# A change to a kernel

A Trainium2 kernel in raw Bass. Each change is traced through the code before it is run; then its result is given, and at the end why.

## The inputs

From the reference program:

~~~python
kernel_name = 'mk_prb_d1_jaxref_r4_4adf6a'
~~~

The reference program's inputs, by name, type and shape:

~~~text
L0_attn_x: float32 [1, 2048, 512]
L0_attn_x_q: float32 [1, 1, 512]
L0_attn_x_k: float32 [1, 1, 512]
L0_attn_x_v: float32 [1, 1, 512]
L0_attn_Wq: float32 [512, 512]
L0_attn_Wk: float32 [512, 512]
L0_attn_Wv: float32 [512, 512]
L0_attn_emb0: float32 [1, 1, 512]
L0_attn_emb1: float32 [1, 1, 512]
L0_ffn_Wr: float32 [64, 512]
L0_ffn_router_bias: float32 [64]
L0_ffn_affinity: float32 [64, 4]
L0_ffn_te_W1: float32 [256, 512]
L0_ffn_te_b1: float32 [256]
L0_ffn_te_W2: float32 [4, 256]
L0_ffn_te_b2: float32 [4]
L0_ffn_Wg: float32 [64, 512, 128]
L0_ffn_Wu: float32 [64, 512, 128]
L0_ffn_Wd: float32 [64, 128, 512]
L0_ffn_Sg: float32 [2, 512, 512]
L0_ffn_Su: float32 [2, 512, 512]
L0_ffn_Sd: float32 [2, 512, 512]
~~~

## The kernel

This version passes the check below. Parts that the changes do not touch are left out, as marked.

~~~python
from contextlib import ExitStack, contextmanager
import concourse.bass as bass
from concourse import mybir
ALU = mybir.AluOpType
ACT = mybir.ActivationFunctionType
AX_X = mybir.AxisListType.X
F32 = mybir.dt.float32
F32R = mybir.dt.float32r
BF16 = mybir.dt.bfloat16
F16 = mybir.dt.float16
I32 = mybir.dt.int32
U32 = mybir.dt.uint32
P = 128
N = 2048
D = 512
DC = D // P
NT = N // P
CH = 512
NCH = N // CH
TPC = CH // P
H = 8
DH = D // H
VW = DH + 1
E = 64
K = 4
F = 128
NS = 8
SLOTS = NT * NS
SCORES_FREE, PROBS_FREE, SUMS_FREE, ROWS_FREE = 2, 4, 2, 2
LIST_SHARE = [[5] * DC, [5] * DC, [8, 8, 8, 0]]
assert sum(map(sum, LIST_SHARE)) == K * NT
WCOLS = DC * 2 * F + D
EPS = 1e-5
THRESHOLD = 0.001
MASKED = -64.0
ND = 4
assert (K * N + E * (P - 1)) // P <= SLOTS <= P
ROW_E0, ROW_E1, ROW_AFF, ROW_RB, ROW_B2 = 0, D, 2 * D, 2 * D + ND * E, 2 * D + ND * E + E
ROW_COLS = ROW_B2 + ND
COL_XQ, COL_XK, COL_XV, COL_B1 = 0, DC, 2 * DC, 3 * DC
COL_COLS = COL_B1 + 2
def at_least(eng, sem, value):
    if not (isinstance(value, int) and value <= 0):
        eng.wait_ge(sem, value)
class Own:
    def __init__(self, eng, sem):
        self.eng, self.sem, self.base, self.n = eng, sem, 0, 0
    def mark(self, ins):
        ins.then_inc(self.sem, 1)
        self.n += 1
    def wait(self):
        self.eng.wait_ge(self.sem, self.base + self.n)
    def step(self, ins):
        self.mark(ins)
        self.wait()
    @contextmanager
    def loop(self, trips, per_trip, first=0):
        outer = self.base + self.n
        with self.eng.Fori(first, first + trips) as i:
            self.base, self.n = outer - first * per_trip + i * per_trip, 0
            yield i
            assert self.n == per_trip, self.n
        self.base, self.n = outer + trips * per_trip, 0
def list_share(m, n):
    share = [LIST_SHARE[m][j] for m in range(3) for j in range(DC)]
    first = sum(share[:m * DC + n])
    return range(first, first + share[m * DC + n])
def slot_steps(step, loop):
    for f in range(NS + 1):
        step(0, f, 0)
    with loop(NT - 2) as i:
        for f in range(1, NS + 1):
            step(i * NS, f, i)
    for f in range(1, NS):
        step((NT - 1) * NS, f, NT - 1)
def build(nc, x, wqkv, cols, rows, wr, te1, te2, wshared, wexperts, out):
    with ExitStack() as ctx:
        def sb(name, shape, dt=F32, phase=ctx):
            return phase.enter_context(nc.sbuf_tensor(name, shape, dt))
        def sem(name):
            return ctx.enter_context(nc.semaphore(name))
        xn_dram = nc.dram_tensor("xn_dram", [N, D], F32, kind="Internal").ap()
        part_dram = nc.dram_tensor("part_dram", [NT, P, D], F32, kind="Internal").ap()
        y_dram = nc.dram_tensor("y_dram", [SLOTS * P, D], F32, kind="Internal").ap()
        xT_dram = nc.dram_tensor("xT_dram", [NT, P, DC, P], F32, kind="Internal").ap()
        q_dram = nc.dram_tensor("q_dram", [D, N], BF16, kind="Internal").ap()
        k_dram = nc.dram_tensor("k_dram", [D, N], BF16, kind="Internal").ap()
        v_dram = nc.dram_tensor("v_dram", [H, P, NT, VW], F32, kind="Internal").ap()
# ... lines 89 to 97 left out
        before = sb("before", [P, P], BF16)
# ... lines 99 to 128 left out
        psum = ctx.enter_context(nc.psum_tensor("psum", [P, 8, CH], F32))
        with ExitStack() as front:
            reg_b = sb("reg_b", [P, NT * D], phase=front)
            reg_c = sb("reg_c", [P, 4608], phase=front)
            XW = N + 8
            xnT = sb("xnT", [P, DC, XW], phase=front)
            w_r = [sb(f"w_r{m}", [P, 2, DC, D], F32R, front) for m in range(3)]
            mix_r = [sb(f"mix_r{b}", [P, 2, DC, CH], F32R, front) for b in range(2)]
            mraw = [sb(f"mraw{b}", [P, DC, CH], phase=front) for b in range(2)]
            bits = [sb("qbits", [P, DC, CH], BF16, front), sb("kbits", [P, DC, CH], BF16, front)]
            vals = sb("vals", [P, H, TPC, VW], phase=front)
        with ExitStack() as early:
# ... lines 141 to 144 left out
            wk_raw = sb("wk_raw", [P, DC, D], phase=early)
        w_raw = [mraw[1], wk_raw, wv_raw]
        with ExitStack() as early:
            for name, shape, dt in (("reg_b__", [P, NT * D], F32), ("reg_c__", [P, 4608], F32), ("xnT__", [P, DC, XW], F32),
# ... lines 149 to 186 left out
            vraw = sb("vraw", [P, 2, NT, VW], phase=end)
            pf = sb("pf", [P, 4, 2, CH], phase=end)
            ph = sb("ph", [P, 4, 2, CH], F32R, end)
            pl = sb("pl", [P, 4, 2, CH], F32R, end)
            v_r = [sb(f"v_r{hh}", [P, 2, NT, VW], F32R, end) for hh in range(2)]
            osb = sb("osb", [VW, 2, CH], phase=end)
            xo = sb("xo", [P, TPC, DH], phase=end)
            rden = sb("rden", [P, TPC], phase=end)
            acc = sb("acc", [P, NT, D], phase=end)
            yrows = sb("yrows", [P, K, D], phase=end)
            ysum = sb("ysum", [P, 2, D], phase=end)
        def gate_up(w, c):
            return w[:, c * 2 * F:(c + 1) * 2 * F]
        def down(w):
            return w[:, DC * 2 * F:WCOLS]
        UP, DOWN, ALL = slice(0, DC * 2 * F), slice(DC * 2 * F, WCOLS), slice(0, WCOLS)
        def as_f32(ap):
            return ap.bitcast(F32)
        x_in = [sem(f"x_in{g}") for g in range(NCH)]
        rows_in, cols_in, te_in, wr_in = sem("rows_in"), sem("cols_in"), sem("te_in"), sem("wr_in")
        w_in = [sem(f"w_in{m}") for m in range(3)]
        dve_own, act_own, pool_own = sem("dve_own"), sem("act_own"), sem("pool_own")
        consts = sem("consts")
        var_eps, rstd_ok, xn_ok, xn_out = sem("var_eps"), sem("rstd_ok"), sem("xn_ok"), sem("xn_out")
        xT_ps, xT_ok, xm_ok = sem("xT_ps"), sem("xT_ok"), sem("xm_ok")
        lg_ps, h1_ps, h1_ok, h1b_ok, z_ps, z_ok, z_exp = (sem(n) for n in (
            "lg_ps", "h1_ps", "h1_ok", "h1b_ok", "z_ps", "z_ok", "z_exp"))
        lg_shift, lg_exp, onehot_ok, rank_ps, count_ps = (sem(n) for n in (
            "lg_shift", "lg_exp", "onehot_ok", "rank_ps", "count_ps"))
        pair_ok, list_ps, eid_ok, eid_ps, idx_ok, eidrow_ok, route_read = (sem(n) for n in (
            "pair_ok", "list_ps", "eid_ok", "eid_ps", "idx_ok", "eidrow_ok", "route_read"))
        qk_read = sem("qk_read")
        xx_ok = sem("xx_ok")
        mixed, mix_high, mix_low = sem("mixed"), sem("mix_high"), sem("mix_low")
        w_high, w_low = [sem(f"w_high{m}") for m in range(3)], [sem(f"w_low{m}") for m in range(3)]
        ones_ok, te2_in = sem("ones_ok"), sem("te2_in")
        scale_ok, v_scaled = sem("scale_ok"), [sem("v_scaled0"), sem("v_scaled1")]
        proj_ps, bits_read, v_read = sem("proj_ps"), sem("bits_read"), sem("v_read")
        sw_in = [sem(f"sw_in{b}") for b in range(2)]
        ew_in = [sem(f"ew_in{r}") for r in range(4)]
        xg_in = [sem(f"xg_in{r}") for r in range(4)]
        bits_ok, bits_out, v_out = sem("bits_ok"), sem("bits_out"), sem("v_out")
        xT_out, xtile_in, gt_ps = sem("xT_out"), sem("xtile_in"), sem("gt_ps")
        x_high, x_low, st_high, st_low = sem("x_high"), sem("x_low"), sem("st_high"), sem("st_low")
        eup_exp, eup_low, edn_high, edn_low = sem("eup_exp"), sem("eup_low"), sem("edn_high"), sem("edn_low")
        sw_high, sw_low = sem("sw_high"), sem("sw_low")
        gu_ps, silu_ok, h_ok, hT_ps, hT_high, hT_low = ([sem(f"{n}_moe"), sem(f"{n}_shared")] for n in (
            "gu_ps", "silu_ok", "h_ok", "hT_ps", "hT_high", "hT_low"))
        y_ps, y_ok, y_out = sem("y_ps"), sem("y_ok"), [sem("y_out0"), sem("y_out1")]
        sh_ps, part_ok, part_out, xt_in = sem("sh_ps"), sem("part_ok"), sem("part_out"), sem("xt_in")
        sh_read = sem("sh_read")
        head_in = [sem("head_in0"), sem("head_in1")]
        acc_in, combined = [sem(f"acc_in{c}") for c in range(NCH)], sem("combined")
        v_high, v_low = [sem("v_high0"), sem("v_high1")], [sem("v_low0"), sem("v_low1")]
        yrows_in, rows_added = sem("yrows_in"), sem("rows_added")
        s_ps, p_exp, p_low, pv_ps, oT_ok, o_ps, o_read, unit_ok, fin_out = (sem(n) for n in (
            "s_ps", "p_exp", "p_low", "pv_ps", "oT_ok", "o_ps", "o_read", "unit_ok", "fin_out"))
        block = ctx.enter_context(nc.Block())
        chunks = list(range(NCH))[::-1]
        units = [(hh, c) for hh in range(2) for c in chunks]
        pairs = [(v, p) for v, (_, c) in enumerate(units) for p in range(2 * (c + 1))]
        NU, NP = len(units), len(pairs)
        first_pair = [min(n for n, (w, _) in enumerate(pairs) if w == v) for v in range(NU)]
        def last_of(v):
            return first_pair[v] + 2 * (units[v][1] + 1)
        def later(steps, v):
            n = last_of(v) + steps
            return n % NP, n >= NP
        SUMS, BACK, ADD = 3, 3, 6
        AHEAD = 3
        ROW_STEPS = (12, 22, 31, 37)
        VALUES_STEPS = (34, 14)
        LEAD = ADD + 1
        def rounds(part, loop):
            part(0, 0, LEAD, None)
            with loop(H // 2 - 1) as m:
                part(m, LEAD, NP, None)
                part(m + 1, 0, LEAD, m)
            part(H // 2 - 1, LEAD, NP, None)
        def low_and_high(n):
            return n % 3 == 2
        def first_column(c, p):
            return CH // 2 if p == 2 * c + 1 else 0
        @block.sync
        def _(sp):
# ... lines 272 to 280 left out
            for m in range(1, 3):
                sp.dma_start(w_raw[m][:, :, :], wqkv[m]).then_inc(w_in[m], 16)
            sp.dma_start(rows_sb[:, :], rows.to_broadcast([P, ROW_COLS])).then_inc(rows_in, 16)
            xnv = xn_dram.rearrange("(t p) d -> p t d", p=P)
            for g in range(NCH):
                sp.wait_ge(xn_ok, (g + 1) * TPC)
                sp.dma_start(xnv[:, g * TPC:(g + 1) * TPC, :], xs[:, g * TPC:(g + 1) * TPC, :]).then_inc(xn_out, 16)
            sp.wait_ge(w_low[1], 1)
            sp.dma_start(te1_sb, te1).then_inc(te_in, 16)
            def load_expert(s, r):
                e = sp.value_load(eid_row[0:1, bass.ds(s, 1)], min_val=0, max_val=E - 1)
                sp.dma_start(eraw[:, r, :], wexperts[bass.ds(e, 1)].rearrange("a p n -> p (a n)")).then_inc(ew_in[r], 16)
            def load_shared(u):
                sp.dma_start(sraw[:, u % 2 * WCOLS:(u % 2 + 1) * WCOLS], wshared[u]).then_inc(sw_in[u % 2], 16)
            def store_bits(c):
                t = slice(c * CH, (c + 1) * CH)
                sp.wait_ge(bits_ok, (c + 1) * 2 * DC)
                for m, d in ((0, q_dram), (1, k_dram)):
                    sp.dma_start(d.rearrange("(c p) n -> p c n", p=P)[:, :, t], bits[m][:, :, :]).then_inc(bits_out, 16)
            def store_values(c):
                sp.wait_ge(v_read, (c + 1) * TPC)
                sp.wait_ge(ones_ok, 1)
                sp.dma_start(v_dram.rearrange("h p t v -> p h t v")[:, :, c * TPC:(c + 1) * TPC],
                             vals[:, :, :, :]).then_inc(v_out, 16)
            for t in range(NT):
                sp.wait_ge(xT_ok, t + 1)
                sp.dma_start(xT_dram[t], xnT[:, :, 1 + t * P:1 + (t + 1) * P]).then_inc(xT_out, 16)
            for c in range(NCH - 1):
                store_bits(c)
                store_values(c)
            sp.wait_ge(xT_out, 16 * NT)
            sp.wait_ge(eidrow_ok, 1)
            sp.wait_ge(route_read, 1)
            sp.wait_ge(mixed, 3 * NCH)
            for s in range(4):
                load_expert(s, s)
            for u in range(2):
                load_shared(u)
            sp.dma_start(xtile[:, :, :], xT_dram[0]).then_inc(xtile_in, 16)
            store_bits(NCH - 1)
            sp.wait_ge(proj_ps, NCH * 3 * DC)
            sp.dma_start(xt[:, :], x[0:P, :]).then_inc(xt_in, 16)
            def load_head(m, hh):
                h = m * 2 + hh
                for dst, d in ((queries, q_dram), (keys, k_dram)):
                    sp.dma_start(dst[:, hh, :], d.rearrange("(h r) n -> h r n", r=DH)[bass.ds(h, 1)].rearrange(
                        "a r n -> r (a n)")).then_inc(head_in[hh], 16)
                sp.dma_start(vraw[:, hh].rearrange("p t v -> p (t v)"), v_dram[bass.ds(h, 1)].rearrange(
                    "a p t v -> p (a t v)")).then_inc(head_in[hh], 16)
            def step(base, f, i):
                s = base + f
                if isinstance(s, int) and s + 2 < NS:
                    sp.wait_ge(sw_low, s + 1)
                    load_shared(s + 2)
                if isinstance(s, int) and s == 1:
                    store_values(NCH - 1)
                if f == 0:
                    return
                if isinstance(s, int) and s == SLOTS - 1:
                    sp.wait_ge(edn_low, SLOTS)
                    sp.wait_ge(eup_low, SLOTS)
                    sp.wait_ge(bits_out, 16 * 2 * NCH)
                    sp.wait_ge(v_out, 16 * NCH)
                    load_head(0, 0)
                    load_head(0, 1)
                sp.wait_ge(y_ok, s)
                sp.dma_start(y_slots[bass.ds(s - 1, 1)].rearrange("a p d -> p (a d)"), ysb[:, (f - 1) % 2, :]).then_inc(
                    y_out[(f - 1) % 2], 16)
                if not isinstance(s, int) or s + 3 < SLOTS:
                    sp.wait_ge(edn_low, s)
                    load_expert(s + 3, (f + 3) % 4)
                if f == 2 and not (isinstance(i, int) and i == NT - 1):
                    sp.wait_ge(st_low, i + 1)
                    sp.dma_start(xtile[:, :, :], xT_dram[bass.ds(i + 1, 1)].rearrange("a p c n -> p (a c) n")).then_inc(xtile_in, 16)
                if f == NS:
                    sp.wait_ge(part_ok, i + 1)
                    sp.dma_start(part_dram[bass.ds(i, 1)].rearrange("a p d -> p (a d)"), psh[:, :]).then_inc(part_out, 16)
                    sp.dma_start(xt[:, :], x[bass.ds((i + 1) * P, P), :]).then_inc(xt_in, 16)
# ... lines 359 to 369 left out
                             part_dram[c * TPC:(c + 1) * TPC].rearrange("t p d -> p t d")).then_inc(acc_in[c], 16)
            with sp.Fori(0, H // 2 - 1) as m:
                for hh in range(2):
                    sp.wait_ge(pv_ps, m * NP + (last_of(NCH * hh + NCH - 1) + PROBS_FREE))
                    load_head(m + 1, hh)
            ov = out.rearrange("(t p) d -> p t d", p=P)
            for heads, units_done in ((slice(0, (H - 1) * DH), H // 2 * NU - 2 * NCH), (slice((H - 1) * DH, D), H // 2 * NU - NCH)):
                for n, c in enumerate(chunks):
                    tiles = slice(c * TPC, (c + 1) * TPC)
                    sp.wait_ge(rows_added, (n + 1) * TPC + ROWS_FREE)
                    sp.wait_ge(unit_ok, units_done + n + 1)
                    sp.dma_start(ov[:, tiles, heads], acc[:, tiles, heads]).then_inc(fin_out, 16)
            sp.wait_ge(fin_out, 16 * 2 * NCH)
        @block.gpsimd
        def _(pool):
            own = Own(pool, pool_own)
            own.mark(pool.memset(ident[:, :], 0.0))
            own.mark(pool.memset(ones_b[:, :], 1.0))
            own.mark(pool.memset(before[:, :], 1.0))
            own.mark(pool.memset(mhalf[:, :], -0.5))
            own.mark(pool.memset(xnT[:, :, 0:1], 0.0))
            own.mark(pool.memset(ones_e[:, :], 1.0))
            own.mark(pool.iota(iota_e[:, :], [[1, E]], base=0, channel_multiplier=0, allow_small_or_imprecise_dtypes=True))
            own.mark(pool.iota(iota_s[:, :], [[1, P]], base=0, channel_multiplier=0, allow_small_or_imprecise_dtypes=True))
            own.mark(pool.iota(tok_i[:, :], [[P, NT]], base=0, channel_multiplier=1, allow_small_or_imprecise_dtypes=True))
            own.step(pool.iota(part_i[:, :], [[0, 1]], base=0, channel_multiplier=1, allow_small_or_imprecise_dtypes=True))
            own.step(pool.affine_select(out=ident[:, :], in_=ident[:, :], compare_op=ALU.not_equal, fill=1.0, base=0,
                                        pattern=[[-1, P]], channel_multiplier=1))
            own.step(pool.affine_select(out=before[:, :], in_=before[:, :], compare_op=ALU.is_gt, fill=0.0, base=0,
                                        pattern=[[1, P]], channel_multiplier=-1))
            pool.tensor_scalar(masked_b[:, :], ident[:, :], MASKED, None, ALU.mult).then_inc(consts, 1)
            def differences(c):
                pool.wait_ge(xT_ok, (c + 1) * TPC)
                at_least(pool, mixed, 3 * c)
                pool.tensor_tensor(xx, xnT[:, :, c * CH:c * CH + CH], xnT[:, :, c * CH + 1:c * CH + CH + 1],
                                   ALU.subtract).then_inc(xx_ok, 1)
            def weights_low(m):
                pool.wait_ge(w_high[m], 1)
                pool.tensor_tensor(w_r[m][:, 1], w_raw[m][:, :, :], as_f32(w_r[m][:, 0]), ALU.subtract).then_inc(w_low[m], 1)
            def input_low(g):
                pool.wait_ge(mix_high, g + 1)
                pool.tensor_tensor(mix_r[g % 2][:, 1], mraw[g % 2][:, :, :], as_f32(mix_r[g % 2][:, 0]),
                                   ALU.subtract).then_inc(mix_low, 1)
            def values_input(c):
                g = 3 * c + 2
                pool.wait_ge(xx_ok, c + 1)
                pool.wait_ge(mix_low, g - 1)
                own.step(pool.tensor_tensor(mraw[g % 2][:, :, :], xx, cols_sb[:, COL_XV:COL_XV + DC].unsqueeze(2).to_broadcast([P, DC, CH]),
                                            ALU.mult))
                pool.tensor_tensor(mraw[g % 2][:, :, :], mraw[g % 2][:, :, :], xnT[:, :, c * CH + 1:c * CH + CH + 1],
                                   ALU.add).then_inc(mixed, 1)
            for g in range(NCH):
                if g == NCH - 1:
                    differences(0)
                pool.wait_ge(var_eps, g + 1)
                t = slice(g * TPC, (g + 1) * TPC)
                pool.tensor_tensor(rstd[:, t], mv[:, t, 1], mhalf[:, :], ALU.pow).then_inc(rstd_ok, 1)
            weights_low(0)
            pool.wait_ge(cols_in, 16)
            for c in range(NCH):
                input_low(3 * c)
                if c == 0:
                    weights_low(1)
                input_low(3 * c + 1)
                values_input(c)
                if c == 0:
                    pool.wait_ge(h1_ps, 1)
                    pool.memset(vals[:, :, :, :].rearrange("p h t v -> p (h t) v")[:, :, DH:VW], 1.0).then_inc(ones_ok, 1)
                    pool.wait_ge(rows_in, 16)
                    pool.tensor_tensor(rows_sb[:, ROW_E1:ROW_E1 + D], rows_sb[:, ROW_E1:ROW_E1 + D],
                                       rows_sb[:, ROW_E0:ROW_E0 + D], ALU.subtract).then_inc(scale_ok, 1)
                input_low(3 * c + 2)
                if c + 1 < NCH:
                    differences(c + 1)
            def gather(s, r):
                own.step(pool.tensor_copy(idx_now[:, r:r + 1], idx[:, bass.ds(s, 1)]))
                pool.nop(nofuse=True)
                pool.indirect_dma_start(out=xg[:, r, :], out_offset=None, in_=xn_dram,
                                        in_offset=bass.IndirectOffsetOnAxis(ap=idx_now[:, r:r + 1], axis=0)).then_inc(
                    xg_in[r], 16)
            pool.wait_ge(xn_out, 16 * NCH)
            pool.wait_ge(idx_ok, 1)
            pool.wait_ge(route_read, 1)
            for s in range(4):
                gather(s, s)
            def step(base, f, i):
                s = base + f
                if f and (not isinstance(s, int) or s + 3 < SLOTS):
                    pool.wait_ge(gt_ps, s)
                    gather(s + 3, (f + 3) % 4)
            slot_steps(step, lambda n: own.loop(n, NS, 1))
            def scale_values(m, hh):
                pool.wait_ge(head_in[hh], m * 48 + 48)
                v = vraw[:, hh, :, 0:DH]
                pool.tensor_tensor(v, v, rows_sb[:, bass.ds(m * (2 * DH) + (ROW_E1 + hh * DH), DH)].unsqueeze(1).to_broadcast([P, NT, DH]),
                                   ALU.mult).then_inc(v_scaled[hh], 1)
            pool.wait_ge(scale_ok, 1)
            scale_values(0, 0)
            pool.wait_ge(y_out[0], 16 * SLOTS // 2)
            pool.wait_ge(y_out[1], 16 * SLOTS // 2)
            pool.wait_ge(part_out, 16 * NT)
            pool.wait_ge(sh_ps, SLOTS)
            pool.nop(nofuse=True).then_inc(combined, 1)
            def experts_sums(m, more):
                for q in range(TPC):
                    if q == 1:
                        scale_values(m, 1)
                    if q == 3 and more:
                        scale_values(m + 1, 0)
                    tile = m * -TPC + (NT - TPC + q)
                    own.step(pool.tensor_copy(idx_now[:, 0:K], sloti[:, bass.ds(tile, 1), :].rearrange("p t k -> p (t k)")))
                    pool.wait_ge(combined, m * TPC + (q + 1))
                    pool.nop(nofuse=True)
                    for k in range(K):
                        pool.indirect_dma_start(
                            out=yrows[:, k, :], out_offset=None, in_=y_dram,
                            in_offset=bass.IndirectOffsetOnAxis(ap=idx_now[:, k:k + 1], axis=0)).then_inc(yrows_in, 16)
                    pool.wait_ge(yrows_in, m * (16 * K * TPC) + 16 * K * (q + 1))
                    pool.wait_ge(rows_added, m * TPC + (q + 1))
                    w = wgt[:, :, bass.ds(tile, 1)].to_broadcast([P, K, D])
                    own.step(pool.tensor_tensor(yrows[:, :, :], yrows[:, :, :], w, ALU.mult))
                    own.step(pool.tensor_tensor(yrows[:, 0:2, :], yrows[:, 0:2, :], yrows[:, 2:4, :], ALU.add))
                    pool.tensor_tensor(ysum[:, q % 2], yrows[:, 0, :], yrows[:, 1, :], ALU.add).then_inc(combined, 1)
            with own.loop(H // 2 - 1, TPC * 3) as m:
                experts_sums(m, True)
            experts_sums(H // 2 - 1, False)
        @block.scalar
        def _(act):
            own = Own(act, act_own)
            def weights_high(m, d):
                act.wait_ge(w_in[m], 16)
                return act.activation(w_r[m][:, 0, d], w_raw[m][:, d], ACT.Copy)
            for t in range(NT):
                act.wait_ge(xT_ps, t + 1)
                act.activation(xnT[:, :, 1 + t * P:1 + (t + 1) * P], psum[:, t % 2, :].rearrange("p (c n) -> p c n", c=DC),
                               ACT.Copy).then_inc(xT_ok, 1)
                if t >= TPC:
                    m, d = divmod(t - TPC, DC)
                    ins = weights_high(m, d)
                    if d == DC - 1:
                        ins.then_inc(w_high[m], 1)
            def input_high(g):
                act.wait_ge(mixed, g + 1)
                at_least(act, proj_ps, (g - 1) * DC)
                act.activation(mix_r[g % 2][:, 0], mraw[g % 2][:, :, :], ACT.Copy).then_inc(mix_high, 1)
            def values(c, tiles=range(TPC)):
                for t in tiles:
                    u = c * 3 * DC + 2 * DC + t
                    act.wait_ge(proj_ps, u + 1)
                    at_least(act, v_out, 16 * c)
                    act.activation(vals[:, :, t, 0:DH],
                                   psum[:, u % 4, :].rearrange("p (h v) -> p h v", h=H), ACT.Sigmoid).then_inc(v_read, 1)
            def projected(c, m):
                for n in range(DC):
                    j, u = (c * 2 + m) * DC + n, (c * 3 + m) * DC + n
                    act.wait_ge(proj_ps, u + 1)
                    at_least(act, bits_read, j - 1)
                    act.activation(qk[:, j % 2], psum[:, u % 4, :], ACT.Copy).then_inc(qk_read, 1)
            input_high(0)
            input_high(1)
            projected(0, 0)
            input_high(2)
            act.wait_ge(h1_ps, 1)
            act.wait_ge(cols_in, 16)
            for j in range(2):
                g = act.activation(h1[:, j:j + 1], psum[:, 6, j:j + 1], ACT.Gelu, bias=cols_sb[:, COL_B1 + j:COL_B1 + j + 1],
                                   scale=1.0 / N)
            g.then_inc(h1_ok, 1)
            projected(0, 1)
            input_high(3)
            values(0, [0, 1])
            act.wait_ge(z_ok, 1)
            act.activation(td[:, 4:8], td[:, 0:4], ACT.Exp, bias=td[:, 8:9], accum_out=td[:, 9:10]).then_inc(z_exp, 1)
            values(0, [2, 3])
            input_high(4)
            act.wait_ge(lg_shift, 1)
            act.activation(ex, ex, ACT.Exp).then_inc(lg_exp, 1)
            for c in range(1, NCH - 1):
                projected(c, 0)
                input_high(3 * c + 2)
                projected(c, 1)
                input_high(3 * c + 3)
                values(c)
                input_high(3 * c + 4)
            projected(NCH - 1, 0)
            input_high(3 * NCH - 1)
            projected(NCH - 1, 1)
            def expert_high(s, f, cols, done, used):
                act.wait_ge(ew_in[f % 4], 16 * (s // 4 + 1) if isinstance(s, int) else (s - f % 4) * 4 + 16)
                at_least(act, used, s - 1)
                act.activation(ew_r[f % 2][:, 0, cols], eraw[:, f % 4, cols], ACT.Copy).then_inc(done, 1)
            def shared_high(u):
                act.wait_ge(sw_in[u % 2], 16 * (u // 2 + 1))
                if u == NS - 1:
                    act.wait_ge(bits_out, 16 * 2 * NCH)
                    act.wait_ge(v_out, 16 * NCH)
                act.activation(sw_r[:, u, 0], sraw[:, u % 2 * WCOLS:(u % 2 + 1) * WCOLS], ACT.Copy).then_inc(sw_high, 1)
            def tokens_high(s, f):
                act.wait_ge(gt_ps, s + 1)
                at_least(act, gu_ps[0], s - 1)
                act.activation(xT_r[:, f % 2, 0], psum[:, 0, :].rearrange("p (c n) -> p c n", c=DC), ACT.Copy).then_inc(x_high, 1)
            def tile_high(i):
                act.wait_ge(xtile_in, i * 16 + 16)
                at_least(act, gu_ps[1], i * NS)
                act.activation(xst_r[:, 0], xtile[:, :, :], ACT.Copy).then_inc(st_high, 1)
            def silu(kind, s):
                act.wait_ge(gu_ps[kind], s + 1)
                at_least(act, h_ok[kind], s)
                act.activation(sg[:, kind], psum[:, 1 + kind, 0:F], ACT.Silu).then_inc(silu_ok[kind], 1)
            def hidden_high(kind, s):
                act.wait_ge(hT_ps[kind], s + 1)
                at_least(act, y_ps if kind == 0 else sh_ps, s)
                act.activation(h_r[:, kind, 0], psum[:, 3 + kind, 0:P], ACT.Copy).then_inc(hT_high[kind], 1)
            def rows_out(y, f):
                act.wait_ge(y_ps, y + 1)
                at_least(act, y_out[f % 2], 16 * (y // 2) if isinstance(y, int) else (y - f % 2) * 8)
                act.activation(ysb[:, f % 2], psum[:, 5 + f % 2, :], ACT.Copy).then_inc(y_ok, 1)
            act.wait_ge(bits_ok, NCH * 2 * DC)
            act.wait_ge(idx_ok, 1)
            act.wait_ge(mixed, 3 * NCH)
            expert_high(0, 0, UP, eup_exp, gu_ps[0])
            expert_high(0, 0, DOWN, edn_high, y_ps)
            values(NCH - 1)
            act.wait_ge(proj_ps, NCH * 3 * DC)
            tile_high(0)
            shared_high(0)
            tokens_high(0, 0)
            def step(base, f, i):
                s = base + f
                more = not isinstance(s, int) or s + 1 < SLOTS
                if more:
                    expert_high(s + 1, f + 1, UP, eup_exp, gu_ps[0])
                silu(0, s)
                if f:
                    hidden_high(1, s - 1)
                if more:
                    tokens_high(s + 1, f + 1)
                if f:
                    rows_out(s - 1, f - 1)
                if more:
                    expert_high(s + 1, f + 1, DOWN, edn_high, y_ps)
                if isinstance(s, int) and s + 1 < NS:
                    shared_high(s + 1)
                silu(1, s)
                hidden_high(0, s)
                if f == NS - 1 and more:
                    tile_high(i + 1)
            slot_steps(step, lambda n: act.Fori(1, 1 + n))
            act.activation(td[:, 0:1], td[:, 9:10], ACT.Exp)
            hidden_high(1, SLOTS - 1)
            rows_out(SLOTS - 1, SLOTS - 1)
            act.wait_ge(edn_low, SLOTS)
            act.wait_ge(eup_low, SLOTS)
# ... lines 623 to 627 left out
            def values_high(m, hh):
                act.wait_ge(v_scaled[hh], m + 1)
                act.activation(v_r[hh][:, 0], vraw[:, hh], ACT.Copy).then_inc(v_high[hh], 1)
            act.nop(nofuse=True).then_inc(p_exp, SCORES_FREE)
            act.nop(nofuse=True).then_inc(oT_ok, SUMS_FREE)
            def sums_out(m, v):
                act.wait_ge(pv_ps, m * NP + (last_of(v) + PROBS_FREE))
                act.wait_ge(o_ps, m * NU + (v + 1))
                act.activation(osb[:, v % 2], psum[0:VW, 4 + v % 2, :], ACT.Copy).then_inc(oT_ok, 1)
            def part(m, a, b, old):
                for n in range(a, b):
# ... lines 639 to 642 left out
                    scores = psum[:, 2 * (n % 2):2 * (n % 2) + 2, o:CH]
                    ins = act.activation(pf[:, n % 4, :, o:CH], scores, ACT.Exp, scale=4.0)
                    if not low_and_high(n):
                        ins = act.activation(ph[:, n % 4, :, o:CH], scores, ACT.Exp, scale=4.0)
                    ins.then_inc(p_exp, 1)
                    if n == 0 and isinstance(m, int):
                        values_high(0, 0)
# ... lines 650 to 669 left out
        def _(pe):
            pe.wait_ge(consts, 1)
            for t in range(NT + 2):
                if t < NT:
                    pe.wait_ge(xn_ok, t + 1)
                    at_least(pe, xT_ok, t - 1)
                    for d in range(DC):
                        mm = pe.transpose(psum[:, t % 2, d * P:(d + 1) * P], xs[:, t, d * P:(d + 1) * P], ident[:, :])
# ... lines 678 to 686 left out
            def in_parts(dst, lhs, rhs, first, last):
                for n, (a, b) in enumerate(((1, 0), (0, 1), (0, 0))):
                    mm = pe.matmul(dst, lhs[a], rhs[b], start=first and n == 0, stop=last and n == 2)
                return mm
            def project(c, m, after=lambda n: None):
                g = 3 * c + m
                pe.wait_ge(w_low[m], 1)
                pe.wait_ge(mix_low, g + 1)
                for n in range(DC):
                    u = g * DC + n
                    if u >= 4:
                        v = u - 4
                        vc, vr = v // (3 * DC), v % (3 * DC)
                        if vr < 2 * DC:
                            pe.wait_ge(qk_read, vc * 2 * DC + vr + 1)
                        else:
                            pe.wait_ge(v_read, vc * TPC + vr - 2 * DC + 1)
                    for d in range(DC):
                        w, x = [w_r[m][:, a, d, :] for a in range(2)], [mix_r[g % 2][:, a, d, :] for a in range(2)]
                        part = slice(n * P, (n + 1) * P)
                        lhs, rhs = ([a[:, part] for a in w], x) if m < 2 else ([a[:, part] for a in x], w)
                        mm = in_parts(psum[:, u % 4, :], lhs, rhs, d == 0, d == DC - 1)
                    mm.then_inc(proj_ps, 1)
                    after(n)
            project(0, 0)
# ... lines 712 to 728 left out
            for m, w in ((0, before), (1, ones_b)):
                for b in range(2):
                    for k in range(K):
                        mm = pe.matmul(psum[:, 4 + 2 * m + b, :], w[:, :], oh[:, k, b * 8:(b + 1) * 8, :].rearrange("p t e -> p (t e)"),
                                       start=k == 0, stop=k == K - 1)
                mm.then_inc(count_ps if m else rank_ps, 1)
            project(1, 2)
            for m in range(3):
# ... lines 737 to 739 left out
            def listed(m, n):
                for j in list_share(m, n):
                    pe.wait_ge(pair_ok, j + 1)
                    pe.matmul(psum[:, 4, 0:P], list_a[:, j % 8, :], list_b[:, j % 8, :], start=j == 0,
                              stop=j == K * NT - 1).then_inc(list_ps, 1)
            for m in range(3):
                project(3, m, lambda n: listed(m, n))
            def transpose_tokens(s, f):
                pe.wait_ge(xg_in[f % 4], 16 * (s // 4 + 1) if isinstance(s, int) else (s - f % 4) * 4 + 16)
                at_least(pe, x_low, s)
                for d in range(DC):
                    mm = pe.transpose(psum[:, 0, d * P:(d + 1) * P], xg[:, f % 4, d * P:(d + 1) * P], ident[:, :])
                mm.then_inc(gt_ps, 1)
            def up(kind, s, lhs, w):
                at_least(pe, h_ok[kind], s)
                for d in range(DC):
                    mm = in_parts(psum[:, 1 + kind, 0:2 * F], [lhs[:, a, d, :] for a in range(2)],
                                  [gate_up(w[:, b], d) for b in range(2)], d == 0, d == DC - 1)
                mm.then_inc(gu_ps[kind], 1)
            def transpose_hidden(kind, s):
                pe.wait_ge(h_ok[kind], s + 1)
                at_least(pe, hT_low[kind], s)
                pe.transpose(psum[:, 3 + kind, 0:P], hb[:, kind, :], ident[:, :]).then_inc(hT_ps[kind], 1)
            def down_expert(y, f):
                pe.wait_ge(edn_low, y + 1)
                pe.wait_ge(hT_low[0], y + 1)
                at_least(pe, y_ok, y - 1)
                w = ew_r[f % 2]
                in_parts(psum[:, 5 + f % 2, :], [h_r[:, 0, a, :] for a in range(2)], [down(w[:, b]) for b in range(2)],
                         True, True).then_inc(y_ps, 1)
            def down_shared(y, f, tile):
                pe.wait_ge(hT_low[1], y + 1)
                u = f % NS
                if u == 0:
                    at_least(pe, sh_read, tile)
                in_parts(psum[:, 7, :], [h_r[:, 1, a, :] for a in range(2)], [down(sw_r[:, u, b]) for b in range(2)],
                         u == 0, u == NS - 1).then_inc(sh_ps, 1)
# ... lines 777 to 781 left out
            def step(base, f, i):
                s = base + f
                pe.wait_ge(x_low, s + 1)
                pe.wait_ge(eup_low, s + 1)
                up(0, s, xT_r[:, f % 2], ew_r[f % 2])
                if f:
                    down_expert(s - 1, f - 1)
                    transpose_hidden(1, s - 1)
                u = f % NS
                tile = i if f < NS else i + 1
                if not isinstance(s, int) or s + 1 < SLOTS:
                    transpose_tokens(s + 1, f + 1)
                if u == 0:
                    pe.wait_ge(st_low, tile + 1)
                if isinstance(s, int) and s < NS:
                    pe.wait_ge(sw_low, s + 1)
                up(1, s, xst_r, sw_r[:, u])
                if f:
                    down_shared(s - 1, f - 1, i)
                transpose_hidden(0, s)
# ... lines 802 to 841 left out
            def back(m, v):
                pe.wait_ge(oT_ok, m * NU + (v + 1 + SUMS_FREE))
                pe.wait_ge(o_read, m * NU + (v + 1))
                for t in range(TPC):
                    mm = pe.transpose(psum[:, 6 + v % 2, t * VW:(t + 1) * VW], osb[:, v % 2, t * P:(t + 1) * P], ident[0:VW, 0:VW])
                mm.then_inc(o_ps, 1)
            def part(m, a, b, old):
                for n in range(a, b):
                    if n + AHEAD < NP:
                        scores(m, n + AHEAD)
                    elif not (isinstance(m, int) and m == H // 2 - 1):
                        scores(m + 1, n + AHEAD - NP)
                    weighted(m, n)
                    for v in range(NU):
                        if later(BACK, v) == (n, False):
                            back(m, v)
                        if later(BACK, v) == (n, True) and old is not None:
                            back(old, v)
            for n in range(AHEAD):
                scores(0, n)
            rounds(part, lambda trips: pe.Fori(0, trips))
            for v in range(NU):
                if later(BACK, v)[1]:
                    back(H // 2 - 1, v)
        @block.vector
        def _(dve):
            own = Own(dve, dve_own)
            for g in range(NCH):
                dve.wait_ge(x_in[g], 16)
                for t in range(g * TPC, (g + 1) * TPC):
                    own.mark(dve.bn_stats(stats[:, t, :], xs[:, t, :]))
                own.wait()
                for t in range(g * TPC, (g + 1) * TPC):
                    own.mark(dve.bn_aggr(mv[:, t, :], stats[:, t, :]))
                own.wait()
                v = mv[:, g * TPC:(g + 1) * TPC, 1]
                dve.tensor_scalar(v, v, EPS, None, ALU.add).then_inc(var_eps, 1)
                if g:
                    normalise(dve, g - 1, rstd_ok, xn_ok, xs, mv, rstd)
            normalise(dve, NCH - 1, rstd_ok, xn_ok, xs, mv, rstd)
            def shift_mix(m, c):
                g = 3 * c + m
                dve.wait_ge(xx_ok, c + 1)
                at_least(dve, mix_low, g - 1)
                if g == 1:
                    dve.wait_ge(w_low[0], 1)
                for d in range(DC):
                    ins = dve.scalar_tensor_tensor(mraw[g % 2][:, d], xx[:, d], cols_sb[:, m * DC + d:m * DC + d + 1],
                                                   xnT[:, d, c * CH + 1:(c + 1) * CH + 1], ALU.mult, ALU.add)
                ins.then_inc(mixed, 1)
            def trigger(m, c, after=lambda n: None):
                for n in range(DC):
                    j = (c * 2 + m) * DC + n
                    dve.wait_ge(qk_read, j + 1)
                    own.mark(dve.tensor_scalar(low, qk[:, j % 2], THRESHOLD, 0.5, ALU.is_gt, ALU.subtract))
                    dve.tensor_scalar(high, qk[:, j % 2], -THRESHOLD, 0.5, ALU.is_ge, ALU.subtract).then_inc(bits_read, 1)
                    dve.wait_ge(bits_read, j + 1)
                    own.wait()
                    at_least(dve, bits_out, 16 * 2 * c)
                    dve.tensor_tensor_scan(bits[m][:, n, :], high, low, bits[m][:, n, CH - 1:CH] if c else -0.5,
                                           ALU.min, ALU.max).then_inc(bits_ok, 1)
                    dve.wait_ge(bits_ok, j + 1)
                    after(n)
            dve.wait_ge(cols_in, 16)
            shift_mix(0, 0)
            shift_mix(1, 0)
            for g in range(NCH):
                dve.wait_ge(xT_ok, (g + 1) * TPC)
                own.mark(dve.tensor_reduce(xm[:, g, :], xnT[:, :, 1 + g * CH:1 + (g + 1) * CH], AX_X, ALU.add))
            own.wait()
            own.step(dve.tensor_tensor(xm[:, 0:2, :], xm[:, 0:2, :], xm[:, 2:4, :], ALU.add))
            dve.tensor_tensor(xm[:, 0, :], xm[:, 0, :], xm[:, 1, :], ALU.add).then_inc(xm_ok, 1)
            dve.wait_ge(w_high[2], 1)
            dve.tensor_tensor(w_r[2][:, 1], w_raw[2][:, :, :], as_f32(w_r[2][:, 0]), ALU.subtract).then_inc(w_low[2], 1)
            dve.wait_ge(w_low[2], 1)
            trigger(0, 0)
            dve.wait_ge(h1_ok, 1)
            for j in range(2):
                ins = dve.tensor_copy(h1b[:, j, :], h1[:, j:j + 1].to_broadcast([P, P]))
            ins.then_inc(h1b_ok, 1)
            shift_mix(0, 1)
            trigger(1, 0)
            shift_mix(1, 1)
# ... lines 925 to 951 left out
            for k in range(K):
                ins = dve.tensor_tensor(oh[:, k], iota_e[:, :].unsqueeze(1).to_broadcast([P, NT, E]),
                                        topf[:, :, k:k + 1].to_broadcast([P, NT, E]), ALU.is_equal)
            ins.then_inc(onehot_ok, 1)
            for m in range(2):
                trigger(m, 1)
# ... lines 958 to 970 left out
            def pair(n):
                t, k = n // K, n % K
                at_least(dve, list_ps, n - 7)
                dve.tensor_scalar(list_a[:, n % 8, :], iota_s[:, :], lof[:, k, t:t + 1], None, ALU.is_equal)
                dve.tensor_scalar(list_b[:, n % 8, :], iota_s[:, :], hif[:, k, t:t + 1], tok_i[:, t:t + 1],
                                  ALU.is_equal, ALU.mult).then_inc(pair_ok, 1)
# ... lines 977 to 1008 left out
            def pairs_of(m, n):
                for j in list_share(m, n):
                    pair(j)
# ... lines 1012 to 1018 left out
            def expert_low(s, f, cols, high, done):
                dve.wait_ge(high, s + 1)
                dve.tensor_tensor(ew_r[f % 2][:, 1, cols], eraw[:, f % 4, cols], as_f32(ew_r[f % 2][:, 0, cols]),
                                  ALU.subtract).then_inc(done, 1)
            def shared_low(u):
                dve.wait_ge(sw_high, u + 1)
                dve.tensor_tensor(sw_r[:, u, 1], sraw[:, u % 2 * WCOLS:(u % 2 + 1) * WCOLS], as_f32(sw_r[:, u, 0]),
                                  ALU.subtract).then_inc(sw_low, 1)
            def tokens_low(s, f):
                dve.wait_ge(x_high, s + 1)
                dve.tensor_tensor(xT_r[:, f % 2, 1], psum[:, 0, :].rearrange("p (c n) -> p c n", c=DC),
                                  as_f32(xT_r[:, f % 2, 0]), ALU.subtract).then_inc(x_low, 1)
            def tile_low(i):
                dve.wait_ge(st_high, i + 1)
                dve.tensor_tensor(xst_r[:, 1], xtile[:, :, :], as_f32(xst_r[:, 0]),
                                  ALU.subtract).then_inc(st_low, 1)
            def hidden(kind, s):
                dve.wait_ge(silu_ok[kind], s + 1)
                at_least(dve, hT_ps[kind], s)
                dve.tensor_tensor(hb[:, kind], psum[:, 1 + kind, F:2 * F], sg[:, kind], ALU.mult).then_inc(h_ok[kind], 1)
            def hidden_low(kind, s):
                dve.wait_ge(hT_high[kind], s + 1)
                dve.tensor_tensor(h_r[:, kind, 1], psum[:, 3 + kind, 0:P], as_f32(h_r[:, kind, 0]),
                                  ALU.subtract).then_inc(hT_low[kind], 1)
            def shared_out(i):
                dve.wait_ge(sh_ps, (i + 1) * NS)
                dve.wait_ge(xt_in, 16 * (i + 1))
                at_least(dve, part_out, 16 * i)
                dve.tensor_tensor(psh[:, :], psum[:, 7, :], xt[:, :], ALU.add).then_inc(sh_read, 1)
                dve.wait_ge(sh_read, i + 1)
                dve.tensor_tensor(psh[:, :], psh[:, :], rows_sb[:, ROW_E0:ROW_E0 + D], ALU.add).then_inc(part_ok, 1)
# ... lines 1050 to 1054 left out
            def step(base, f, i):
                s = base + f
                more = not isinstance(s, int) or s + 1 < SLOTS
                if more:
                    expert_low(s + 1, f + 1, UP, eup_exp, eup_low)
                hidden(0, s)
                if f:
                    hidden_low(1, s - 1)
                if more:
                    tokens_low(s + 1, f + 1)
                    expert_low(s + 1, f + 1, DOWN, edn_high, edn_low)
                hidden(1, s)
                hidden_low(0, s)
                if f == NS:
                    shared_out(i)
                if isinstance(s, int) and s + 1 < NS:
                    shared_low(s + 1)
                if f == NS - 1 and more:
                    tile_low(i + 1)
# ... lines 1074 to 1079 left out
            def add_rows(m, q):
                tile = m * -TPC + (NT - TPC + q)
                dve.wait_ge(combined, m * TPC + (q + 2))
                dst = acc[:, bass.ds(tile, 1), :].rearrange("p a d -> p (a d)")
                dve.tensor_tensor(dst, dst, ysum[:, q % 2], ALU.add).then_inc(rows_added, 1)
                dve.wait_ge(rows_added, m * TPC + (q + 1 + ROWS_FREE))
            def values_low(m, hh):
                dve.wait_ge(v_high[hh], m + 1)
                dve.tensor_tensor(v_r[hh][:, 1], vraw[:, hh], as_f32(v_r[hh][:, 0]), ALU.subtract).then_inc(v_low[hh], 1)
            def add(m, v):
                hh, c = units[v]
                dve.wait_ge(o_ps, m * NU + (v + 1 + SUMS_FREE))
                o = psum[:, 6 + v % 2, 0:TPC * VW].rearrange("p (t v) -> p t v", v=VW)
                own.step(dve.reciprocal(rden[:, :], o[:, :, DH]))
                dve.tensor_tensor(xo[:, :, :], o[:, :, 0:DH], rden[:, :].unsqueeze(2).to_broadcast([P, TPC, DH]), ALU.mult).then_inc(o_read, 1)
                dve.wait_ge(o_read, m * NU + (v + 1 + SUMS_FREE))
                dst = acc[:, c * TPC:(c + 1) * TPC, bass.ds(m * (2 * DH) + hh * DH, DH)]
                dve.tensor_tensor(dst, dst, xo[:, :, :], ALU.add).then_inc(unit_ok, 1)
                dve.wait_ge(unit_ok, m * NU + (v + 1))
# ... lines 1099 to 1127 left out
def normalise(dve, g, rstd_ok, xn_ok, xs, mv, rstd):
    dve.wait_ge(rstd_ok, g + 1)
    for t in range(g * TPC, (g + 1) * TPC):
        dve.tensor_scalar(xs[:, t, :], xs[:, t, :], mv[:, t, 0:1], rstd[:, t:t + 1], ALU.subtract, ALU.mult).then_inc(xn_ok, 1)
def kernel(**inputs):
# ... lines 1133 to 1135 left out
    def get(name):
        return np.asarray(inputs[name])
    def rows_to_partitions(w):
        return w.reshape(DC, P, w.shape[1]).transpose(1, 0, 2)
    def unit_weights(gate, up, down):
        u = gate.shape[0]
        gu = np.stack([gate.reshape(u, DC, P, F), up.reshape(u, DC, P, F)], axis=3)
        gu = gu.transpose(0, 2, 1, 3, 4).reshape(u, P, DC * 2 * F)
        return np.concatenate([gu, down], axis=2)
    def split_shared(w):
        return w.reshape(2, D, NS // 2, F).transpose(0, 2, 1, 3).reshape(NS, D, F)
    def by_partition(v):
        return v.reshape(-1, P).T
# ... lines 1149 to 1162 left out
    aps = [nc.dram_tensor(n, a.shape, mybir.dt.from_np(a.dtype), kind="ExternalInput").ap() for n, a in arrays.items()]
    aps.append(nc.dram_tensor("out", (N, D), F32, kind="ExternalOutput").ap())
# ... lines 1165 to 1168 left out
~~~

## The check

Each version is built for the chip and then run in the instruction-level simulator with its race detector on. The run must end, and the outputs must be finite and agree with the reference within bounds. A version can fail by a data race, a semaphore race, a deadlock, NaN or inf, wrong values, a read of memory that it has not written, or a refusal by the build. The simulator fills memory that was never written with NaN and refuses most reads of bytes that still belong to an earlier tile. The race detector takes semaphore waits and drains, with what follows from them, as order. Queue order serves between TensorE's matmuls and transposes, except in the row-tile case below; on another engine it does not order a compute instruction's write after an earlier compute instruction's read, whatever the distance. It also counts as data races, when nothing orders them, two engines on one PSUM bank and 32-partition quadrant, reads included; two matmuls from different row tiles of one tiling mode into one bank and quadrant; and two Pool instructions in which different Q7 cores both read or both write the same 16 partitions, the cores being counted from each operand's start partition. A wait on an engine's compute instruction covers its earlier compute instructions. Most reads of SBUF or PSUM bytes last written under another tensor's name are refused, padding included.

## Change 1, to the kernel above

~~~diff
--- before.py
+++ after.py
@@ -430,17 +430,19 @@
                 input_low(3 * c)
                 if c == 0:
                     weights_low(1)
-                input_low(3 * c + 1)
-                values_input(c)
-                if c == 0:
+                    input_low(1)
+                    values_input(0)
                     pool.wait_ge(h1_ps, 1)
                     pool.memset(vals[:, :, :, :].rearrange("p h t v -> p (h t) v")[:, :, DH:VW], 1.0).then_inc(ones_ok, 1)
                     pool.wait_ge(rows_in, 16)
                     pool.tensor_tensor(rows_sb[:, ROW_E1:ROW_E1 + D], rows_sb[:, ROW_E1:ROW_E1 + D],
                                        rows_sb[:, ROW_E0:ROW_E0 + D], ALU.subtract).then_inc(scale_ok, 1)
-                input_low(3 * c + 2)
+                else:
+                    values_input(c)
+                    input_low(3 * c + 1)
                 if c + 1 < NCH:
                     differences(c + 1)
+                input_low(3 * c + 2)
             def gather(s, r):
                 own.step(pool.tensor_copy(idx_now[:, r:r + 1], idx[:, bass.ds(s, 1)]))
                 pool.nop(nofuse=True)
@@ -496,6 +498,10 @@
         @block.scalar
         def _(act):
             own = Own(act, act_own)
+            def input_high(g):
+                act.wait_ge(mixed, g + 1)
+                at_least(act, proj_ps, (g - 1) * DC)
+                act.activation(mix_r[g % 2][:, 0], mraw[g % 2][:, :, :], ACT.Copy).then_inc(mix_high, 1)
             def weights_high(m, d):
                 act.wait_ge(w_in[m], 16)
                 return act.activation(w_r[m][:, 0, d], w_raw[m][:, d], ACT.Copy)
@@ -503,15 +509,13 @@
                 act.wait_ge(xT_ps, t + 1)
                 act.activation(xnT[:, :, 1 + t * P:1 + (t + 1) * P], psum[:, t % 2, :].rearrange("p (c n) -> p c n", c=DC),
                                ACT.Copy).then_inc(xT_ok, 1)
-                if t >= TPC:
+                if TPC <= t < 3 * TPC:
                     m, d = divmod(t - TPC, DC)
                     ins = weights_high(m, d)
                     if d == DC - 1:
                         ins.then_inc(w_high[m], 1)
-            def input_high(g):
-                act.wait_ge(mixed, g + 1)
-                at_least(act, proj_ps, (g - 1) * DC)
-                act.activation(mix_r[g % 2][:, 0], mraw[g % 2][:, :, :], ACT.Copy).then_inc(mix_high, 1)
+                if t == NT - 3:
+                    input_high(0)
             def values(c, tiles=range(TPC)):
                 for t in tiles:
                     u = c * 3 * DC + 2 * DC + t
@@ -525,8 +529,10 @@
                     act.wait_ge(proj_ps, u + 1)
                     at_least(act, bits_read, j - 1)
                     act.activation(qk[:, j % 2], psum[:, u % 4, :], ACT.Copy).then_inc(qk_read, 1)
-            input_high(0)
             input_high(1)
+            for d in range(DC):
+                ins = weights_high(2, d)
+            ins.then_inc(w_high[2], 1)
             projected(0, 0)
             input_high(2)
             act.wait_ge(h1_ps, 1)
~~~

### Trace

1. Hunks, in order.
 - Pool loop, c = 0: the order `input_low(0)`, `weights_low(1)`, `input_low(1)`, `values_input(0)`, ones memset, scale subtract is kept.
 - Pool loop, c ≥ 1: `values_input(c)` now comes before `input_low(3c+1)`. Touches `mraw`, `mix_r`, `xx`, and `mixed`, `mix_low`, `pool_own`.
 - Pool loop, every c: `differences(c + 1)` now precedes `input_low(3c+2)`. Touches `xx`, `xx_ok`.
 - ACT: the definition of `input_high` moves up, with the same body.
 - ACT transpose loop: weights are split only for t = 4..11 (m = 0, 1), and `input_high(0)` runs after t = 13.
 - ACT afterwards: `input_high(1)`, then the four `weights_high(2, d)` with `w_high[2]`, then `projected(0, 0)`.

2. ACT hunk, deadlock question: can `input_high(0)` at t = 13 wait for something that needs t = 14 or 15? It waits `mixed` ≥ 1, which `shift_mix(0, 0)` supplies. That waits `xx_ok` ≥ 1 from `differences(0)`, which waits `xT_ok` ≥ 4. On DVE, all normalise calls come first; they need `rstd_ok` ≤ 4, which Pool gives after `differences(0)`. DVE's reductions, which need `xT_ok` up to 16, come after `shift_mix(1, 0)`. No cycle: ACT stops at t = 13, DVE delivers, ACT goes on.

3. `input_high(1)` waits `mixed` ≥ 2. `shift_mix(1, 0)` has `if g == 1: dve.wait_ge(w_low[0], 1)`, because `w_raw[0]` is `mraw[1]`. `weights_low(0)` waits `w_high[0]`, incremented at t = 7. So it is met. In the order of `mixed` for chunk 0, increments 1 and 2 are both DVE's; Pool's `values_input(0)` comes after `input_low(1)`, whose `mix_high` ≥ 2 implies `mixed` ≥ 2. The third increment is therefore ordered last.

4. `w_high[2]` moved behind `input_high(1)`. Its waiter on DVE is `dve.wait_ge(w_high[2], 1)`, after the reductions. `input_high(1)` needs only earlier DVE work, so this closes. The source `wv_raw` is read somewhat later than before; the lines that say which later tensor overlays it are left out, so nothing is concluded there.

5. `differences(c + 1)` before `input_low(3c+2)`: does it overwrite `xx` while it is read? It waits `at_least(pool, mixed, 3 * c)` with the new c, for c + 1 = 1 the value 3: both `shift_mix` of chunk 0 and `values_input(0)`. All readers of `xx` for that chunk are counted. Can it block `input_low(2)` for ever? `mixed` = 3 needs nothing from `input_low(2)`. For c = 1 the value is 6: `shift_mix(1, 1)` waits `mix_low` ≥ 3, and `input_low(2)` was issued in the former trip. No cycle.

6. Now `values_input(c)` before `input_low(3c+1)`, with c = 1. `g = 5`, buffer `mraw[1]`. It waits `xx_ok` ≥ 2 and `mix_low` ≥ 4. `input_low(3)`, the reader of `mraw[1]` for g = 3, is the fourth increment, so the buffer is free. `input_high(3)` is also done through `mix_high`. The write after read on `mraw[1]` closes.

7. What about the counter `mixed`? Its consumers count in order: `act.wait_ge(mixed, g + 1)`. For g = 4 the wait is 5, meant to be met by `shift_mix(1, 1)` (DVE, `ins.then_inc(mixed, 1)`). `values_input(1)` increments the same semaphore, meant as number 6. Formerly `input_low(4)` stood between: it waits `mix_high` ≥ 5, and `input_high(4)` waits `mixed` ≥ 5, so the DVE increment was before Pool's. That line is now behind `values_input(1)`.

8. Does another path order `shift_mix(1, 1)` before `values_input(1)`? Pool's requirements at that point are:
 - `mix_low` ≥ 4, hence `mix_high` ≥ 4, hence `mixed` ≥ 4 and `proj_ps` ≥ 8. `mixed` = 4 is chunk 0's three plus `shift_mix(0, 1)`.
 - ACT's `projected(0, 1)` before `input_high(3)` waits `bits_read` up to j − 1 = 6, which are instructions inside `trigger(1, 0)`.

 DVE's order is `shift_mix(0, 1)`, `trigger(1, 0)`, `shift_mix(1, 1)`. The last lies behind everything Pool has seen: after `bits_read` 6, DVE still runs the rest of `trigger(1, 0)` and four `scalar_tensor_tensor`. Nothing reaches back to it.

9. From the other side: `shift_mix(1, 1)` waits `xx_ok` ≥ 2 and `mix_low` ≥ 3, neither of which waits for `values_input(1)`. So the two increments are unordered. With `mixed` at 4, either one makes it 5, and ACT's `wait_ge(mixed, 5)` in `input_high(4)` can be met by Pool's, unless ACT's wait on `z_ok` before it already covers `shift_mix(1, 1)`. If it is met so, ACT would read `mraw[0]` before DVE has finished filling it for g = 4. The engines have independent streams synchronised only by semaphores, as the Trainium skill's architecture page says, so no queue order helps.

10. Is the misordering certain in the simulated time? Pool's two passes over 2048 elements per partition are slow; the Trainium skill's GPSIMD page gives about 4.5 µs for one such add. DVE may well arrive first, so values may come out right in the run. But the two increments are unordered in every schedule. The same occurs at c = 2 (wait 8 for g = 7) and c = 3 (wait 11 for g = 10), unless the omitted DVE lines order them.

11. Other waits on `mixed`: `differences` uses 3c and the late ones use 12, totals that include both increments. `input_high(5)` waits 6, the total. Only the middle value of each chunk is ambiguous. Each `shift_mix(0, c+1)` is held behind `xx_ok`, so chunks do not mix.

12. Weighing: the ACT hunk and the `differences` move are ordered and show no cycle. The swap of `values_input(c)` with `input_low(3c+1)` removes the only order between DVE's and Pool's increments of `mixed`. The forecast is a semaphore race on `mixed` at `input_high(4)`; the unordered read of `mraw[0]` is the data-race consequence and ranks second.

Verdict before the run: it fails with a semaphore race (chance of passing: 4 in 100).

### Result

The version failed with a semaphore race.

~~~text
SemaphoreRace: Pool (I-836) increments semaphore 143:mixed from 8 to 9 and is not ordered after Activation (I-1572)'s wait for it >= 8, which can be met by DVE (I-6480) (incremented it to 8) and also by this update: on hardware the wait may pass after either.
~~~

## Trying a fix

Steps 7 to 10 found it; the message shows c = 2: Pool's `mixed` 8 to 9 is `values_input(2)`, Activation's wait for 8 is `input_high(7)`, DVE's increment to 8 is `shift_mix(1, 2)`. Inside `values_input`, Pool must wait for `mixed` ≥ g before its counted add, keeping the swap.

~~~diff
--- before.py
+++ after.py
@@ -417,4 +417,5 @@
                 own.step(pool.tensor_tensor(mraw[g % 2][:, :, :], xx, cols_sb[:, COL_XV:COL_XV + DC].unsqueeze(2).to_broadcast([P, DC, CH]),
                                             ALU.mult))
+                pool.wait_ge(mixed, g)
                 pool.tensor_tensor(mraw[g % 2][:, :, :], mraw[g % 2][:, :, :], xnT[:, :, c * CH + 1:c * CH + CH + 1],
                                    ALU.add).then_inc(mixed, 1)
~~~

With g = 3c + 2 the wait takes in both DVE increments of the chunk, so Pool's increment follows everything that `input_high(3c + 1)` counts, for every c. The new risk is a cycle, but `shift_mix(1, c)` needs `mix_low` only up to 3c, already issued by Pool, and it always preceded `input_low(3c + 1)`. Left-out DVE lines and the moved weight split could still hide a second fault; that risk looks small. Chance of passing: 90 in 100.

The patched version passed the check.

The patched version passed, so both DVE increments before Pool's add cure the fault, in the simulator; it was not run on a chip. That `shift_mix(1, 2)` makes the increment to 8 rested on left-out lines. The swap stays, but Pool's add gives up its freedom to run ahead of `shift_mix(1, c)`; the multiply before it keeps that freedom. For c = 0 the new wait is redundant, since `input_low(1)` already implies it. The moved hunks were not tested alone.

## Why change 1 failed

The rule behind the message: an increment that a wait does not count, but that can meet it in place of a counted one, must be ordered after that wait, or after the increments that the wait counts. In the passing kernel `input_low(3 * c + 1)` stood before `values_input(c)`. Its wait on `mix_high` is met only after ACT has passed its own wait on `mixed`, so Pool's increment came after that wait.

A chip could be harmed (not run): the architecture page says engines synchronise only through semaphores, so ACT could copy `mraw[1]` before DVE has filled it.

The trace in hindsight. The trace's forecast of a semaphore race was right. Steps 7 to 9 decided it.

Step 12, "at `input_high(4)`": the reported wait belongs to `input_high(7)`, which step 10 did list as "c = 2 (wait 8 for g = 7)". The message does not say why chunk 2 is named.

Step 2, "`rstd_ok` ≤ 4, which Pool gives after `differences(0)`": only the fourth increment follows it; the first three come before. Its no-deadlock finding stands.

Step 11, "Only the middle value of each chunk is ambiguous": chunk 0's is not, since `values_input(0)` still follows `input_low(1)`, as step 3 found, and chunk 1's is not, since ACT's wait on `z_ok` before `input_high(4)` already covers `shift_mix(1, 1)`.

The result settles step 10's doubt for chunk 2: the left-out DVE lines supply no order there. Step 4's doubt about the overlay on `wv_raw` rested on left-out lines; the patched version keeps the moved weight split and passed.

To carry over. When operations are reordered on an engine that shares a counting semaphore with another engine, check for each intermediate count waited on that the later increment still follows that wait, or the increments that it counts; a removed wait on a downstream semaphore may have been the only link.
